# A change to a kernel

A Trainium2 kernel in Tile for eight cores. Each change is traced through the code before it is run; then its result is given, and at the end why.

## The inputs

From the reference program:

~~~python
kernel_name = 'mk_adj_resnorm_d2_adj_128_c4e846'
def setup_float32(seed: int = 0):
    np.random.seed(seed)
    _w = jnp.asarray
    def _rec_inputs():
        import jax
        import jax.numpy as jnp
        _gk = jax.random.key(0)
        x = -0.0003929 + 0.9999 * jax.random.normal(jax.random.fold_in(_gk, 1), (16, 1024, 128), jnp.float32)
        _a = jax.random.bernoulli(jax.random.fold_in(_gk, 2), 0.015625, (1024, 1024))
        _a = jnp.logical_or(_a, jnp.swapaxes(_a, -1, -2))
        _a = jnp.logical_or(_a, jnp.eye(1024, dtype=bool))
        _af = _a.astype(jnp.float32)
        _af = _af * jax.random.uniform(jax.random.fold_in(_gk, 3), (1024, 1024), jnp.float32, 0.05, 0.00012207)
        adj = _af
        return x, adj
    x, adj = _rec_inputs()
    def _L0_gnn_setup():
        import jax, jax.numpy as jnp
        import numpy as np
        key = jax.random.key(0)
        k1, k2, k3, k4 = jax.random.split(key, 4)
        B, N, F_in, F_out = (16, 8192, 128, 128)
        x = jax.random.normal(k1, (B, N, F_in), dtype=jnp.float32)
        adj = jax.random.uniform(k2, (N, N), dtype=jnp.float32) / N
        stdv = 1.0 / np.sqrt(F_in)
        weight = jax.random.uniform(k3, (F_in, F_out), dtype=jnp.float32, minval=-stdv, maxval=stdv)
        bias = jax.random.uniform(k4, (F_out,), dtype=jnp.float32, minval=-stdv, maxval=stdv)
        return {'x': x, 'adj': adj, 'weight': weight, 'bias': bias}
    _L0_gnn_all = _L0_gnn_setup()
    _L0_gnn_in = {k: v for k, v in _L0_gnn_all.items() if k in ('weight', 'bias', )}
    del _L0_gnn_all
    def _L1_gnn_setup():
        import jax, jax.numpy as jnp
        import numpy as np
        B, N, D = (32, 1024, 128)
        TIME_STEP = 5
        key = jax.random.key(0)
        ks = jax.random.split(key, 12)
        s2 = 1.0 / np.sqrt(2 * D)
        s1 = 1.0 / np.sqrt(D)
        return {'input': jax.random.normal(ks[0], (B, N, D), jnp.float32), 'in_matrix': jax.random.uniform(ks[1], (N, N), jnp.float32), 'out_matrix': jax.random.uniform(ks[2], (N, N), jnp.float32), 'w3_w': jax.random.normal(ks[3], (D, 2 * D), jnp.float32) * s2, 'w3_b': jnp.zeros((D,), jnp.float32), 'u3_w': jax.random.normal(ks[4], (D, D), jnp.float32) * s1, 'u3_b': jnp.zeros((D,), jnp.float32), 'w4_w': jax.random.normal(ks[5], (D, 2 * D), jnp.float32) * s2, 'w4_b': jnp.zeros((D,), jnp.float32), 'w5_w': jax.random.normal(ks[6], (D, 2 * D), jnp.float32) * s2, 'w5_b': jnp.zeros((D,), jnp.float32), 'u5_w': jax.random.normal(ks[7], (D, D), jnp.float32) * s1, 'u5_b': jnp.zeros((D,), jnp.float32), 'time_step': TIME_STEP}
    _L1_gnn_all = _L1_gnn_setup()
    _L1_gnn_in = {k: v for k, v in _L1_gnn_all.items() if k in ('w3_w', 'w3_b', 'u3_w', 'u3_b', 'w4_w', 'w4_b', 'w5_w', 'w5_b', 'u5_w', 'u5_b', )}
    del _L1_gnn_all
    return {
        "x": x,
        "adj": adj,
        "L0_gnn_weight": _L0_gnn_in["weight"],
        "L0_gnn_bias": _L0_gnn_in["bias"],
        "L1_gnn_w3_w": _L1_gnn_in["w3_w"],
        "L1_gnn_w3_b": _L1_gnn_in["w3_b"],
        "L1_gnn_u3_w": _L1_gnn_in["u3_w"],
        "L1_gnn_u3_b": _L1_gnn_in["u3_b"],
        "L1_gnn_w4_w": _L1_gnn_in["w4_w"],
        "L1_gnn_w4_b": _L1_gnn_in["w4_b"],
        "L1_gnn_w5_w": _L1_gnn_in["w5_w"],
        "L1_gnn_w5_b": _L1_gnn_in["w5_b"],
        "L1_gnn_u5_w": _L1_gnn_in["u5_w"],
        "L1_gnn_u5_b": _L1_gnn_in["u5_b"],
    }
def setup_inputs():
    return {k: jnp.asarray(v).astype(jnp.bfloat16) for k, v in setup_float32(0).items()}
~~~

## The kernel

This version passes the check below.

~~~python
import concourse.bass as bass
from concourse import mybir
from concourse.kernels.custom_comms.operand import get_peer_info
from concourse.libnrt import PhysicalAddress, logical_to_physical_core_id
from concourse.masks import make_identity
BF16 = mybir.dt.bfloat16
F32 = mybir.dt.float32
ACTF = mybir.ActivationFunctionType
ALU = mybir.AluOpType
ET = mybir.EngineType
N = 1024
D = 128
KB = 8
STEPS = 5
EPS = 1e-5
def rank_address(arm, rank):
    logical = arm.logical - arm.logical % 8 + rank
    return PhysicalAddress.from_phys(logical_to_physical_core_id(logical, arm.node_id_4), node_id=arm.node_id_4)
def input_shard_spec():
    return {"x": (("core_a", "core_b", "hbm"), None, None)}
def kernel(tc, ins, outs):
    nc = tc.nc
    out = outs[0]
    x = ins["x"]
    with (
        tc.sbuf_pool(name="const", bufs=1) as const,
        tc.sbuf_pool(name="work", bufs=2) as work,
        tc.sbuf_pool(name="state", bufs=1) as state,
        tc.psum_pool(name="pbig", bufs=3) as pbig,
        tc.psum_pool(name="prz", bufs=2) as prz,
        tc.psum_pool(name="phv", bufs=2) as phv,
        tc.psum_pool(name="ptr", bufs=1) as ptr,
    ):
        adjT = [const.tile([128, KB, 512], BF16, name=f"adjT{j}") for j in range(2)]
        xs = [const.tile([128, KB, D], BF16, name=f"x{b}") for b in range(2)]
        def load_adj(i):
            nc.sync.dma_start_transpose(out=adjT[i // 2][:, :, (i % 2) * 256 : (i % 2 + 1) * 256], in_=ins["adj"][i * 256 : (i + 1) * 256, :])
        w0 = const.tile([128, D], BF16, name="w0")
        brow = const.tile([1, D], BF16, name="brow")
        wsb = {}
        for k in ("w3_w", "w4_w", "w5_w", "u3_w", "u5_w"):
            wsb[k] = const.tile([128, 256 if k[0] == "w" else 128], BF16, name=k)
        load_adj(0)
        nc.sync.dma_start(out=xs[0][:], in_=x[0].rearrange("(k p) d -> p k d", p=128))
        load_adj(1)
        nc.scalar.dma_start(out=w0[:], in_=ins["L0_gnn_weight"][:, :])
        nc.scalar.dma_start(out=brow[:], in_=ins["L0_gnn_bias"].rearrange("(o d) -> o d", o=1))
        load_adj(2)
        nc.sync.dma_start(out=xs[1][:], in_=x[1].rearrange("(k p) d -> p k d", p=128))
        load_adj(3)
        for k in ("w3_w", "w4_w", "w5_w", "u3_w", "u5_w"):
            nc.sync.dma_start(out=wsb[k][:], in_=ins["L1_gnn_" + k][:, :])
        bcol = {}
        for k in ("w3_b", "w4_b", "w5_b", "u3_b", "u5_b"):
            t = const.tile([128, 1], BF16, name=k)
            nc.sync.dma_start(out=t[:], in_=ins["L1_gnn_" + k].rearrange("(p o) -> p o", o=1))
            bcol[k] = t
        ident = const.tile([128, 128], BF16, name="ident")
        make_identity(nc, ident[:])
        nident = const.tile([128, 128], BF16, name="nident")
        nc.vector.tensor_scalar(nident[:], ident[:], -1.0, None, op0=ALU.mult)
        ones = const.tile([1, 128], BF16, name="ones")
        nc.vector.memset(ones[:], 1.0)
        brow4 = const.tile([1, 4, D], BF16, name="brow4")
        for i in range(4):
            nc.vector.tensor_copy(brow4[:, i, :], brow[:])
        eps = const.tile([128, 1], F32, name="eps")
        nc.vector.memset(eps[:], EPS)
        neghalf = const.tile([128, 8], F32, name="neghalf")
        nc.vector.memset(neghalf[:], -0.5)
        center = const.tile([128, 128], BF16, name="center")
        nc.vector.tensor_scalar(center[:], ident[:], 1.0 / D, None, op0=ALU.subtract)
        bz = const.tile([128, 1], F32, name="bz")
        nc.gpsimd.tensor_add(bz[:], bcol["w3_b"][:], bcol["u3_b"][:])
        br = const.tile([128, 1], F32, name="br")
        nc.gpsimd.tensor_add(br[:], bcol["w4_b"][:], bcol["u3_b"][:])
        bh = const.tile([128, 1], F32, name="bh")
        nc.gpsimd.tensor_add(bh[:], bcol["w5_b"][:], bcol["u5_b"][:])
        wT = const.tile([128, 5, 128], BF16, name="wT")
        def prep_weights():
            pw = prz.tile([128, 512], F32, name="rz")
            pw2 = prz.tile([128, 512], F32, name="rz")
            def grp(dst, terms):
                for i, (ap, rhs) in enumerate(terms):
                    nc.tensor.matmul(dst, lhsT=ap, rhs=rhs[:], start=(i == 0), stop=(i == len(terms) - 1))
            w3, w4, w5 = wsb["w3_w"], wsb["w4_w"], wsb["w5_w"]
            grp(pw[:, 0:128], [(w4[:, 0:128], ident), (w4[:, 128:256], ident)])
            grp(pw[:, 128:256], [(w3[:, 0:128], ident), (w3[:, 128:256], ident), (w4[:, 0:128], nident), (w4[:, 128:256], nident)])
            grp(pw[:, 256:384], [(w5[:, 0:128], ident), (w5[:, 128:256], ident)])
            grp(pw2[:, 0:128], [(wsb["u3_w"][:], ident)])
            grp(pw2[:, 128:256], [(wsb["u5_w"][:], ident)])
            nc.scalar.activation(wT[:, 0:3, :], pw[:, 0:384].rearrange("p (a d) -> p a d", a=3), ACTF.Copy)
            nc.scalar.activation(wT[:, 3:5, :], pw2[:, 0:256].rearrange("p (a d) -> p a d", a=2), ACTF.Copy)
        W4T, WDT, W5T, U3T, U5T = [wT[:, i, :] for i in range(5)]
        hN0 = [state.tile([128, KB, D], BF16, name=f"hN0_{b}") for b in range(2)]
        hN = [[state.tile([128, KB, D], BF16, name=f"hN_{b}_{i}") for i in range(2)] for b in range(2)]
        hT0 = [[state.tile([128, 512], BF16, name=f"hT0_{b}_{j}") for j in range(2)] for b in range(2)]
        curN = [hN0[0], hN0[1]]
        curT = [[hT0[b][j] for j in range(2)] for b in range(2)]
        def mm_adj(ps, src, j, ks):
            for k in ks:
                nc.tensor.matmul(ps[:], lhsT=src[:, k, :], rhs=adjT[j][:, k, :], start=(k == 0), stop=(k == KB - 1))
        wz = const.tile([128, 512], BF16, name="wz")
        nc.vector.memset(wz[:], 0.0)
        def warm(n):
            pw = phv.tile([128, 512], F32, name="hv")
            for _ in range(n):
                nc.tensor.matmul(pw[:], lhsT=wz[:, :128], rhs=wz[:], start=True, stop=True)
        L = {}
        def s1(b, j, h):
            if h == 0:
                py = pbig.tile([128, 512], F32, name="big")
                L[b, j] = dict(py=py, yT=work.tile([128, 512], BF16, name="yT"))
            py, yT = L[b, j]["py"], L[b, j]["yT"]
            sl = slice(256 * h, 256 * h + 256)
            for k in range(KB):
                nc.tensor.matmul(py[:, sl], lhsT=xs[b][:, k, :], rhs=adjT[j][:, k, sl], start=(k == 0), stop=(k == KB - 1))
        def ycopy(b, j):
            py, yT = L[b, j]["py"], L[b, j]["yT"]
            for h in range(2):
                sl = slice(256 * h, 256 * h + 256)
                nc.scalar.activation(yT[:, sl], py[:, sl], ACTF.Copy)
        def s2a(b, j):
            ps = prz.tile([128, 4, 128], F32, name="rz") if b == 0 else phv.tile([128, 4, 128], F32, name="hv")
            L[b, j]["ps"] = ps
            nc.tensor.matmul(ps[:], lhsT=ident[:], rhs=xs[b][:, 4 * j : 4 * j + 4, :], start=True, stop=False)
        def s2b(b, j):
            ps, yT = L[b, j]["ps"], L[b, j]["yT"]
            for i in range(4):
                nc.tensor.matmul(ps[:, i, :], lhsT=yT[:, i * 128 : (i + 1) * 128], rhs=w0[:], start=False, stop=False, skip_group_check=True)
            nc.tensor.matmul(ps[:], lhsT=ones[:], rhs=brow4[:], start=False, stop=True)
        def stats(b, j):
            ps = L[b, j]["ps"]
            st = work.tile([128, 4, 6], F32, name="st")
            ag = work.tile([128, 4, 2], F32, name="ag")
            rs = work.tile([128, 4], F32, name="rs")
            for i in reversed(range(4)):
                nc.vector.bn_stats(st[:, i, :], ps[:, i, :])
            for i in reversed(range(4)):
                nc.vector.bn_aggr(ag[:, i, :], st[:, i, :])
            if (b, j) == (1, 1):
                nc.gpsimd.tensor_scalar(rs[:], ag[:, :, 1], EPS, None, op0=ALU.add)
                nc.gpsimd.tensor_tensor(rs[:], rs[:], neghalf[:, :4], op=ALU.pow)
            else:
                nc.scalar.activation(rs[:], ag[:, :, 1], ACTF.Sqrt, bias=eps[:])
            L[b, j].update(ag=ag, rs=rs)
        def norm(b, j):
            ps, ag, rs = L[b, j]["ps"], L[b, j]["ag"], L[b, j]["rs"]
            nb = work.tile([128, 4], F32, name="nb")
            if (b, j) != (1, 1):
                nc.vector.reciprocal(rs[:], rs[:])
            nc.vector.scalar_tensor_tensor(nb[:], ag[:, :, 0], -1.0, rs[:], op0=ALU.mult, op1=ALU.mult)
            for i in range(4):
                dst = hN0[b][:, 4 * j + i, :]
                if i < 2:
                    nc.scalar.activation(dst, ps[:, i, :], ACTF.Identity, bias=nb[:, i : i + 1], scale=rs[:, i : i + 1])
                else:
                    nc.vector.tensor_scalar(dst, ps[:, i, :], rs[:, i : i + 1], nb[:, i : i + 1], op0=ALU.mult, op1=ALU.add)
        def s3(b, j):
            pt = ptr.tile([128, 512], BF16, name="tr")
            for i in range(4):
                nc.tensor.transpose(pt[:, i * 128 : (i + 1) * 128], hN0[b][:, 4 * j + i, :], ident[:])
            nc.vector.tensor_copy(hT0[b][j][:], pt[:])
        mT = [[None, None], [None, None]]
        padj = [[None, None], [None, None]]
        def adj_part(b, j, half, ks=None):
            ks = ks or range(4 * half, 4 * half + 4)
            if ks[0] == 0:
                padj[b][j] = pbig.tile([128, 512], F32, name="big")
            mm_adj(padj[b][j], curN[b], j, ks)
            if ks[-1] == KB - 1:
                mT[b][j] = work.tile([128, 512], BF16, name=f"mT{j}")
                if j == 0:
                    nc.scalar.activation(mT[b][j][:], padj[b][j][:], ACTF.Copy)
                else:
                    nc.vector.tensor_copy(mT[b][j][:], padj[b][j][:])
        G = {}
        def g1(b, j, lo=0, w=512):
            prz_t = prz.tile([128, 512], F32, name="rz")
            sl = slice(lo, lo + w)
            nc.tensor.matmul(prz_t[:, :w], lhsT=U3T, rhs=curT[b][j][:, sl], start=True, stop=False)
            nc.tensor.matmul(prz_t[:, :w], lhsT=W4T, rhs=mT[b][j][:, sl], start=False, stop=True)
            r = work.tile([128, 512], BF16, name=f"r{j}")
            nc.scalar.activation(r[:, :w], prz_t[:, :w], ACTF.Sigmoid, bias=br[:])
            G[b, j, lo] = dict(rz=prz_t, r=r)
        def g2(b, j, lo=0, w=512):
            g = G[b, j, lo]
            sl = slice(lo, lo + w)
            nc.tensor.matmul(g["rz"][:, :w], lhsT=WDT, rhs=mT[b][j][:, sl], start=False, stop=True, skip_group_check=True)
            z = work.tile([128, 512], BF16, name=f"z{j}")
            rh = work.tile([128, 512], BF16, name=f"rh{j}")
            nc.vector.tensor_mul(rh[:, :w], g["r"][:, :w], curT[b][j][:, sl])
            nc.scalar.activation(z[:, :w], g["rz"][:, :w], ACTF.Sigmoid, bias=bz[:])
            hv = phv.tile([128, 512], F32, name="hv")
            nc.tensor.matmul(hv[:, :w], lhsT=W5T, rhs=mT[b][j][:, sl], start=True, stop=False)
            g.update(z=z, rh=rh, hv=hv)
        def g3(b, j, lo=0, w=512):
            g = G[b, j, lo]
            sl = slice(lo, lo + w)
            nc.tensor.matmul(g["hv"][:, :w], lhsT=U5T, rhs=g["rh"][:, :w], start=False, stop=True)
            hvs = work.tile([128, 512], BF16, name=f"hvs{j}")
            nc.scalar.activation(hvs[:, :w], g["hv"][:, :w], ACTF.Tanh, bias=bh[:])
            d = work.tile([128, 512], BF16, name=f"d{j}")
            nc.vector.tensor_sub(d[:, :w], hvs[:, :w], curT[b][j][:, sl])
            nc.vector.tensor_mul(d[:, :w], g["z"][:, :w], d[:, :w])
            hn = work.tile([128, 512], BF16, name=f"hT_{b}_{j}")
            nc.vector.tensor_add(hn[:, :w], curT[b][j][:, sl], d[:, :w])
            g["hn"] = hn
        def g4(b, j, t):
            g = G[b, j, 0]
            pt = ptr.tile([128, 4, 128], BF16, name="tr")
            for i in range(4):
                nc.tensor.transpose(pt[:, i, :], g["hn"][:, i * 128 : (i + 1) * 128], ident[:])
            nc.vector.tensor_copy(hN[b][t % 2][:, 4 * j : 4 * j + 4, :], pt[:])
            curT[b][j] = g["hn"]
        everys = [state.tile([128, 8, 256], BF16, name=f"every{c}") for c in range(8)]
        E = {}
        def tail_adj(p, b, j, lo, w, half):
            if half == 0:
                E[p + "pb"] = pbig.tile([128, 512], F32, name="big")
            for k in range(4 * half, 4 * half + 4):
                nc.tensor.matmul(E[p + "pb"][:, :w], lhsT=curN[b][:, k, :], rhs=adjT[j][:, k, lo : lo + w], start=(k == 0), stop=(k == KB - 1))
        def tail_copy(p, b, j, lo, w, eng):
            if w == 512 or (b, j, w) not in E:
                E[(b, j, w)] = mT[b][j] = work.tile([128, 512], BF16, name=f"mT{j}")
            dst, src = mT[b][j][:, lo : lo + w], E[p + "pb"][:, :w]
            if eng == "A":
                nc.scalar.activation(dst, src, ACTF.Copy)
            else:
                nc.vector.tensor_copy(dst, src)
        def tail_gate(p, b, j, lo, w, what, t):
            last = t == STEPS - 1
            sl = slice(lo, lo + w)
            def sb(n):
                return state.tile([128, w], BF16, name=p + n) if last else work.tile([128, 512], BF16, name=f"{n}{j}")
            if what in ("g1", "w5") and p + "h" not in E:
                E[p + "h"], E[p + "m"] = curT[b][j], mT[b][j]
            if what == "g1":
                E[p + "rz"] = prz.tile([128, 512], F32, name="rz")
            h, m = E[p + "h"][:, sl], E[p + "m"][:, sl]
            if what == "g1":
                nc.tensor.matmul(E[p + "rz"][:, :w], lhsT=U3T, rhs=h, start=True, stop=False)
                nc.tensor.matmul(E[p + "rz"][:, :w], lhsT=W4T, rhs=m, start=False, stop=True)
            elif what == "ra":
                E[p + "r"] = sb("r")
                nc.scalar.activation(E[p + "r"][:], E[p + "rz"][:, :w], ACTF.Sigmoid, bias=br[:])
            elif what == "wd":
                nc.tensor.matmul(E[p + "rz"][:, :w], lhsT=WDT, rhs=m, start=False, stop=True, skip_group_check=True)
            elif what == "za":
                E[p + "z"] = sb("z")
                nc.scalar.activation(E[p + "z"][:], E[p + "rz"][:, :w], ACTF.Sigmoid, bias=bz[:])
            elif what == "rh":
                E[p + "rh"] = sb("rh")
                nc.vector.tensor_mul(E[p + "rh"][:], E[p + "r"][:], h)
            elif what == "w5":
                E[p + "hv"] = phv.tile([128, 512], F32, name="hv")
                nc.tensor.matmul(E[p + "hv"][:, :w], lhsT=W5T, rhs=m, start=True, stop=False)
            elif what == "u5":
                nc.tensor.matmul(E[p + "hv"][:, :w], lhsT=U5T, rhs=E[p + "rh"][:], start=False, stop=True)
            elif what == "ta":
                E[p + "hvs"] = sb("hvs")
                nc.scalar.activation(E[p + "hvs"][:], E[p + "hv"][:, :w], ACTF.Tanh, bias=bh[:])
            elif what == "ds":
                E[p + "d"] = sb("d")
                nc.vector.tensor_sub(E[p + "d"][:], E[p + "hvs"][:], h)
            elif what == "dm":
                nc.vector.tensor_mul(E[p + "d"][:], E[p + "z"][:], E[p + "d"][:])
            elif what == "da":
                hn = work.tile([128, 512], BF16, name=f"hT_{b}_{j}")
                nc.vector.tensor_add(hn[:], h, E[p + "d"][:])
                curT[b][j] = hn
        def tail_turn(p, b, j, t, what):
            if what == "tp":
                E[p + "tr"] = ptr.tile([128, 4, 128], BF16, name="tr")
                for i in range(4):
                    nc.tensor.transpose(E[p + "tr"][:, i, :], curT[b][j][:, i * 128 : (i + 1) * 128], ident[:])
            else:
                nc.vector.tensor_copy(hN[b][t % 2][:, 4 * j : 4 * j + 4, :], E[p + "tr"][:])
                curN[b] = hN[b][t % 2]
        def tail_norm(c, g, b, j, lo, off, what):
            p = f"N{c}_"
            every = everys[c]
            src = every[:, 0, :]
            if what == "mm":
                pool = dict(big=pbig, rz=prz, hv=phv, tr=ptr)[NORM_POOLS[c]]
                ps = E[p + "ps"] = pool.tile([128, 4, 128], F32, name=NORM_POOLS[c])
                terms = [(curT[b][j], lo), (hT0[b][j], lo), (E[g + "d"], off)]
                for i in range(2):
                    for n, (t, o) in enumerate(terms):
                        nc.tensor.matmul(ps[:, i, :], lhsT=t[:, o + i : o + 256 : 2], rhs=center[:], start=(n == 0), stop=(n == 2))
                E[p + "ag"] = state.tile([128, 2, 2], F32, name=p + "ag")
                E[p + "rs"] = state.tile([128, 2], F32, name=p + "rs")
                return
            ps, ag, rs = E[p + "ps"], E[p + "ag"], E[p + "rs"]
            if what == "sq":
                sq = work.tile([128, 128], BF16, name="sq")
                nc.scalar.activation(sq[:], ps[:, 0, :], ACTF.Square, scale=D**-0.5, accum_out=ag[:, 0, 1:2])
            elif what == "bn":
                E[p + "st"] = state.tile([128, 6], F32, name=p + "st")
                nc.vector.bn_stats(E[p + "st"][:], ps[:, 1, :])
            elif what == "ag":
                nc.vector.bn_aggr(ag[:, 1, :], E[p + "st"][:])
            elif what == "pa":
                if c < POOL_NORMS:
                    nc.gpsimd.tensor_scalar(rs[:], ag[:, :, 1], EPS, None, op0=ALU.add)
                else:
                    nc.scalar.activation(rs[:], ag[:, :, 1], ACTF.Sqrt, bias=eps[:])
            elif what == "pw":
                if c < POOL_NORMS:
                    nc.gpsimd.tensor_tensor(rs[:], rs[:], neghalf[:, :2], op=ALU.pow)
                else:
                    nc.vector.reciprocal(rs[:], rs[:])
            elif what == "nm":
                nc.vector.tensor_mul(src.rearrange("p (k d) -> p k d", d=D), ps[:, :2, :], rs[:].unsqueeze(2).broadcast_to([128, 2, 128]))
            elif what == "sd":
                rows = slice(512 * j + lo, 512 * j + lo + 256)
                for arm in tc.SwitchCoreId([ET.Pool, ET.SP]):
                    r = arm.logical % 8
                    root = rank_address(arm, 0)
                    if r != 0:
                        to = get_peer_info(arm.pa, root)
                        tcc.remote_dma(every[:, r, :], src, remote_sem=tcc.sems[c], pid=to.peer_pid, routing_id=to.peer_routing_id, dma_engine_mask=to.peer_dma_mask)
                    else:
                        total = sum(get_peer_info(rank_address(arm, q), root).peer_dma_mask.bit_count() for q in range(1, 8))
                        tcc.wait_entry_barrier(synchronizes=[])
                        tcc.wait_inc(tcc.sems[c], total, acquire=[every[:, 1:, :]])
                        o = out.rearrange("(r b) n d -> b r n d", b=2)[b, :, rows, :]
                        nc.sync.dma_start(out=o.rearrange("r (p k) d -> p r (k d)", p=128), in_=every[:])
        GATES = {
            "A0": (0, 0, 0, 512, 3), "A1": (0, 1, 0, 512, 3), "B0": (1, 0, 0, 512, 3), "B1": (1, 1, 0, 512, 3),
            "LA0": (0, 0, 0, 512, 4), "LA1": (0, 1, 0, 512, 4), "LB0": (1, 0, 0, 512, 4),
            "LB10": (1, 1, 0, 256, 4), "LB11": (1, 1, 256, 256, 4),
        }
        PRODUCTS = {
            "Bj0": (1, 0, 0, 512), "Bj1": (1, 1, 0, 512), "Aj0": (0, 0, 0, 512), "Aj1": (0, 1, 0, 512),
            "LBj0": (1, 0, 0, 512), "LBj10": (1, 1, 0, 256), "LBj11": (1, 1, 256, 256),
        }
        NORMS = [
            ("LA0_", 0, 0, 0, 0), ("LA0_", 0, 0, 256, 256), ("LA1_", 0, 1, 0, 0), ("LA1_", 0, 1, 256, 256),
            ("LB0_", 1, 0, 0, 0), ("LB0_", 1, 0, 256, 256), ("LB10_", 1, 1, 0, 0), ("LB11_", 1, 1, 256, 0),
        ]
        NORM_POOLS = ["tr", "big", "tr", "big", "hv", "big", "big", "big"]
        POOL_NORMS = 6
        def tail_op(name, eng, pend):
            p, what = name.rsplit("_", 1) if "_" in name else ("", name)
            if what == "tbl":
                nc.scalar.activation(scr[:], eps[:], ACTF.Sqrt)
            elif p == "B1p":
                tail_turn(p, pend[0], pend[1], pend[2], what)
            elif p[0] == "N":
                tail_norm(int(p[1:]), *NORMS[int(p[1:])], what)
            elif p in PRODUCTS:
                b, j, lo, w = PRODUCTS[p]
                if what == "mc":
                    tail_copy(p + "_", b, j, lo, w, eng)
                else:
                    tail_adj(p + "_", b, j, lo, w, int(what[1]))
            elif what in ("tp", "tc"):
                b, j, lo, w, t = GATES[p]
                tail_turn(p + "_", b, j, t, what)
            else:
                b, j, lo, w, t = GATES[p]
                tail_gate(p + "_", b, j, lo, w, what, t)
        TAIL = """
            A0_g1:P A0_w5:P A0_ra:A A1_g1:P A1_w5:P A0_rh:V A1_ra:A A0_wd:P A0_u5:P A0_za:A Bj0_a0:P A1_rh:V A0_ta:A A1_u5:P A0_ds:V B1p_tp:P A1_ta:A
            A1_wd:P A0_dm:V Bj1_a0:P B1p_tc:V A1_za:A A1_ds:V A1_dm:V Bj0_a1:P A0_da:V A1_da:V A0_tp:P Bj0_mc:A Bj1_a1:P A0_tc:V Aj0_a0:P Bj1_mc:V
            A1_tp:P B0_g1:P A1_tc:V B1_g1:P B0_ra:A Aj0_a1:P B1_ra:A B0_rh:V B1_rh:V B0_w5:P Aj0_mc:A B0_u5:P B0_wd:P B0_ta:A Aj1_a0:P B0_za:A B0_ds:V
            B1_w5:P B0_dm:V LA0_g1:P B0_da:V B1_u5:P LA0_ra:A B1_wd:P Aj1_a1:P B1_ta:A LA0_rh:V B1_za:A B1_ds:V LA0_w5:P Aj1_mc:V LA0_u5:P B0_tp:P
            LA0_ta:A LA0_wd:P B1_dm:V LA1_g1:P B0_tc:V LA0_za:A B1_da:V LBj0_a0:P LA0_ds:V LA1_ra:A LA0_dm:V LA1_rh:V B1_tp:P LA1_w5:P B1_tc:V
            LA1_u5:P LBj0_a1:P LA1_ta:A LA1_ds:V N0_mm:P LBj0_mc:A LA1_wd:P N0_bn:V N1_mm:P N0_sq:A N0_ag:V LA1_za:A LB0_g1:P N0_pa:G N1_bn:V N0_pw:G
            N1_sq:A N1_ag:V LB0_w5:P LA1_dm:V LB0_ra:A LBj10_a0:P N1_pa:G N0_nm:V N1_pw:G N3_mm:P LB0_rh:V N2_mm:P N3_bn:V N3_sq:A N0_sd:G N1_nm:V
            LB0_u5:P N2_sq:A LB0_wd:P N2_bn:V LB0_ta:A LBj11_a0:P N2_ag:V N3_ag:V N2_pa:G LB0_za:A LBj10_a1:P N1_sd:G LB0_ds:V N2_pw:G LBj11_a1:P
            LB0_dm:V LBj10_mc:V N3_pa:G N4_mm:P N2_nm:V N3_pw:G LB10_g1:P LBj11_mc:V N4_sq:A N5_mm:P N4_bn:V LB10_ra:A N2_sd:G N3_nm:V LB11_g1:P
            N5_sq:A LB10_w5:P N4_ag:V LB10_rh:V LB11_ra:A N4_pa:G N5_bn:V LB10_u5:P N4_pw:G N5_ag:V LB11_wd:P LB11_rh:V LB10_ta:A LB10_wd:P N3_sd:G
            LB11_za:A N4_nm:V N5_pa:G LB10_za:A LB10_ds:V LB11_w5:P N5_pw:G LB11_u5:P LB10_dm:V LB11_ta:A N6_mm:P N4_sd:G N5_nm:V tbl:A LB11_ds:V
            LB11_dm:V N6_bn:V N7_mm:P N6_ag:V N5_sd:G N6_sq:A N7_bn:V N6_pa:A N7_sq:A N7_ag:V N6_pw:V N7_pa:A N6_nm:V N7_pw:V N6_sd:G N7_nm:V N7_sd:G
        """.split()
        with tc.collective(replica_groups=[list(range(8))], shared_outs=[e[:] for e in everys], sems=8) as tcc:
            with tc.manual_schedule(engines={ET.PE}):
                with tc.manual_schedule(engines={ET.Activation, ET.DVE}):
                    scr = const.tile([128, 1], F32, name="scr")
                    nc.scalar.activation(scr[:], eps[:], ACTF.Sqrt)
                    warm(11)
                    s1(0, 0, 0)
                    s1(0, 0, 1)
                    ycopy(0, 0)
                    s2a(0, 0)
                    s2b(0, 0)
                    stats(0, 0)
                    s1(0, 1, 0)
                    s1(1, 0, 0)
                    s1(1, 0, 1)
                    norm(0, 0)
                    ycopy(1, 0)
                    s2a(1, 0)
                    s1(0, 1, 1)
                    s2b(1, 0)
                    stats(1, 0)
                    ycopy(0, 1)
                    s2a(0, 1)
                    s3(0, 0)
                    s1(1, 1, 0)
                    s2b(0, 1)
                    s1(1, 1, 1)
                    norm(1, 0)
                    stats(0, 1)
                    ycopy(1, 1)
                    s2a(1, 1)
                    s3(1, 0)
                    adj_part(0, 0, 0)
                    s2b(1, 1)
                    norm(0, 1)
                    nc.scalar.activation(scr[:], eps[:], ACTF.Sigmoid)
                    stats(1, 1)
                    adj_part(0, 1, 0)
                    prep_weights()
                    s3(0, 1)
                    adj_part(0, 0, 1)
                    adj_part(0, 1, 1)
                    norm(1, 1)
                pend = None
                for ph in range(2 * STEPS - 4):
                    t, Y = ph // 2, ph % 2
                    X = 1 - Y
                    g1(Y, 0)
                    adj_part(X, 0, 0)
                    g2(Y, 0)
                    g1(Y, 1)
                    adj_part(X, 1, 0)
                    if pend:
                        g4(*pend)
                        curN[pend[0]] = hN[pend[0]][pend[2] % 2]
                    g3(Y, 0)
                    g2(Y, 1)
                    if ph == 0:
                        s3(1, 1)
                    adj_part(X, 0, 1)
                    g3(Y, 1)
                    adj_part(X, 1, 1, range(4, 6))
                    g4(Y, 0, t)
                    curN[Y] = hN[Y][t % 2]
                    adj_part(X, 1, 1, range(6, 8))
                    pend = (Y, 1, t)
            with tc.manual_schedule(engines={ET.PE, ET.Activation, ET.DVE, ET.Pool}):
                curT[pend[0]][pend[1]] = G[pend[0], pend[1], 0]["hn"]
                for op in TAIL:
                    name, eng = op.split(":")
                    tail_op(name, eng, pend)
~~~

## The check

Each version is built for the chip and then run in the instruction-level simulator with its race detector on. The run must end, and the outputs must be finite and agree with the reference within bounds. A version can fail by a data race, a semaphore race, a deadlock, NaN or inf, wrong values, a read of memory that it has not written, or a refusal by the build. The simulator fills memory that was never written with NaN and refuses most reads of bytes that still belong to an earlier tile. Tile gives a tile its slot at its first write; tiles of one tag take their slots in the order in which the code first writes them, while other ready work may be reordered; a deadlock over slots is found when the kernel is built.

## Change 1, to the kernel above

~~~diff
--- before.py
+++ after.py
@@ -77,20 +77,6 @@
         bh = const.tile([128, 1], F32, name="bh")
         nc.gpsimd.tensor_add(bh[:], bcol["w5_b"][:], bcol["u5_b"][:])
         wT = const.tile([128, 5, 128], BF16, name="wT")
-        def prep_weights():
-            pw = prz.tile([128, 512], F32, name="rz")
-            pw2 = prz.tile([128, 512], F32, name="rz")
-            def grp(dst, terms):
-                for i, (ap, rhs) in enumerate(terms):
-                    nc.tensor.matmul(dst, lhsT=ap, rhs=rhs[:], start=(i == 0), stop=(i == len(terms) - 1))
-            w3, w4, w5 = wsb["w3_w"], wsb["w4_w"], wsb["w5_w"]
-            grp(pw[:, 0:128], [(w4[:, 0:128], ident), (w4[:, 128:256], ident)])
-            grp(pw[:, 128:256], [(w3[:, 0:128], ident), (w3[:, 128:256], ident), (w4[:, 0:128], nident), (w4[:, 128:256], nident)])
-            grp(pw[:, 256:384], [(w5[:, 0:128], ident), (w5[:, 128:256], ident)])
-            grp(pw2[:, 0:128], [(wsb["u3_w"][:], ident)])
-            grp(pw2[:, 128:256], [(wsb["u5_w"][:], ident)])
-            nc.scalar.activation(wT[:, 0:3, :], pw[:, 0:384].rearrange("p (a d) -> p a d", a=3), ACTF.Copy)
-            nc.scalar.activation(wT[:, 3:5, :], pw2[:, 0:256].rearrange("p (a d) -> p a d", a=2), ACTF.Copy)
         W4T, WDT, W5T, U3T, U5T = [wT[:, i, :] for i in range(5)]
         hN0 = [state.tile([128, KB, D], BF16, name=f"hN0_{b}") for b in range(2)]
         hN = [[state.tile([128, KB, D], BF16, name=f"hN_{b}_{i}") for i in range(2)] for b in range(2)]
@@ -106,61 +92,6 @@
             pw = phv.tile([128, 512], F32, name="hv")
             for _ in range(n):
                 nc.tensor.matmul(pw[:], lhsT=wz[:, :128], rhs=wz[:], start=True, stop=True)
-        L = {}
-        def s1(b, j, h):
-            if h == 0:
-                py = pbig.tile([128, 512], F32, name="big")
-                L[b, j] = dict(py=py, yT=work.tile([128, 512], BF16, name="yT"))
-            py, yT = L[b, j]["py"], L[b, j]["yT"]
-            sl = slice(256 * h, 256 * h + 256)
-            for k in range(KB):
-                nc.tensor.matmul(py[:, sl], lhsT=xs[b][:, k, :], rhs=adjT[j][:, k, sl], start=(k == 0), stop=(k == KB - 1))
-        def ycopy(b, j):
-            py, yT = L[b, j]["py"], L[b, j]["yT"]
-            for h in range(2):
-                sl = slice(256 * h, 256 * h + 256)
-                nc.scalar.activation(yT[:, sl], py[:, sl], ACTF.Copy)
-        def s2a(b, j):
-            ps = prz.tile([128, 4, 128], F32, name="rz") if b == 0 else phv.tile([128, 4, 128], F32, name="hv")
-            L[b, j]["ps"] = ps
-            nc.tensor.matmul(ps[:], lhsT=ident[:], rhs=xs[b][:, 4 * j : 4 * j + 4, :], start=True, stop=False)
-        def s2b(b, j):
-            ps, yT = L[b, j]["ps"], L[b, j]["yT"]
-            for i in range(4):
-                nc.tensor.matmul(ps[:, i, :], lhsT=yT[:, i * 128 : (i + 1) * 128], rhs=w0[:], start=False, stop=False, skip_group_check=True)
-            nc.tensor.matmul(ps[:], lhsT=ones[:], rhs=brow4[:], start=False, stop=True)
-        def stats(b, j):
-            ps = L[b, j]["ps"]
-            st = work.tile([128, 4, 6], F32, name="st")
-            ag = work.tile([128, 4, 2], F32, name="ag")
-            rs = work.tile([128, 4], F32, name="rs")
-            for i in reversed(range(4)):
-                nc.vector.bn_stats(st[:, i, :], ps[:, i, :])
-            for i in reversed(range(4)):
-                nc.vector.bn_aggr(ag[:, i, :], st[:, i, :])
-            if (b, j) == (1, 1):
-                nc.gpsimd.tensor_scalar(rs[:], ag[:, :, 1], EPS, None, op0=ALU.add)
-                nc.gpsimd.tensor_tensor(rs[:], rs[:], neghalf[:, :4], op=ALU.pow)
-            else:
-                nc.scalar.activation(rs[:], ag[:, :, 1], ACTF.Sqrt, bias=eps[:])
-            L[b, j].update(ag=ag, rs=rs)
-        def norm(b, j):
-            ps, ag, rs = L[b, j]["ps"], L[b, j]["ag"], L[b, j]["rs"]
-            nb = work.tile([128, 4], F32, name="nb")
-            if (b, j) != (1, 1):
-                nc.vector.reciprocal(rs[:], rs[:])
-            nc.vector.scalar_tensor_tensor(nb[:], ag[:, :, 0], -1.0, rs[:], op0=ALU.mult, op1=ALU.mult)
-            for i in range(4):
-                dst = hN0[b][:, 4 * j + i, :]
-                if i < 2:
-                    nc.scalar.activation(dst, ps[:, i, :], ACTF.Identity, bias=nb[:, i : i + 1], scale=rs[:, i : i + 1])
-                else:
-                    nc.vector.tensor_scalar(dst, ps[:, i, :], rs[:, i : i + 1], nb[:, i : i + 1], op0=ALU.mult, op1=ALU.add)
-        def s3(b, j):
-            pt = ptr.tile([128, 512], BF16, name="tr")
-            for i in range(4):
-                nc.tensor.transpose(pt[:, i * 128 : (i + 1) * 128], hN0[b][:, 4 * j + i, :], ident[:])
-            nc.vector.tensor_copy(hT0[b][j][:], pt[:])
         mT = [[None, None], [None, None]]
         padj = [[None, None], [None, None]]
         def adj_part(b, j, half, ks=None):
@@ -215,11 +146,96 @@
             curT[b][j] = g["hn"]
         everys = [state.tile([128, 8, 256], BF16, name=f"every{c}") for c in range(8)]
         E = {}
-        def tail_adj(p, b, j, lo, w, half):
-            if half == 0:
+        POOLS = dict(big=pbig, rz=prz, hv=phv, tr=ptr)
+        def bank(key, shape=(128, 512)):
+            E[key] = POOLS[BANKS[key]].tile(list(shape), F32, name=BANKS[key])
+            return E[key]
+        def first(p, b, q, what, eng):
+            cols = slice(256 * q, 256 * q + 256)
+            half = slice(256 * (q % 2), 256 * (q % 2) + 256)
+            if what == "s1":
+                py = bank(p + "py")
+                for k in range(KB):
+                    nc.tensor.matmul(py[:, :256], lhsT=xs[b][:, k, :], rhs=adjT[q // 2][:, k, half], start=(k == 0), stop=(k == KB - 1))
+            elif what == "yc":
+                E[p + "yT"] = state.tile([128, 256], BF16, name=p + "yT")
+                if eng == "A":
+                    nc.scalar.activation(E[p + "yT"][:], E[p + "py"][:, :256], ACTF.Copy)
+                else:
+                    nc.vector.tensor_copy(E[p + "yT"][:], E[p + "py"][:, :256])
+            elif what == "sa":
+                ps = bank(p + "ps", (128, 4, 128))
+                nc.tensor.matmul(ps[:, :2, :], lhsT=ident[:], rhs=xs[b][:, 2 * q : 2 * q + 2, :], start=True, stop=False)
+            elif what == "sb":
+                ps = E[p + "ps"]
+                for i in range(2):
+                    nc.tensor.matmul(ps[:, i, :], lhsT=E[p + "yT"][:, i * 128 : (i + 1) * 128], rhs=w0[:], start=False, stop=False, skip_group_check=True)
+                nc.tensor.matmul(ps[:, :2, :], lhsT=ones[:], rhs=brow4[:, :2, :], start=False, stop=True)
+            elif what == "bn":
+                E[p + "st"] = state.tile([128, 2, 6], F32, name=p + "st")
+                for i in range(2):
+                    nc.vector.bn_stats(E[p + "st"][:, i, :], E[p + "ps"][:, i, :])
+            elif what == "ag":
+                E[p + "ag"] = state.tile([128, 2, 2], F32, name=p + "ag")
+                E[p + "rs"] = state.tile([128, 2], F32, name=p + "rs")
+                for i in range(2):
+                    nc.vector.bn_aggr(E[p + "ag"][:, i, :], E[p + "st"][:, i, :])
+            elif what == "sq":
+                if eng == "A":
+                    nc.scalar.activation(E[p + "rs"][:], E[p + "ag"][:, :, 1], ACTF.Sqrt, bias=eps[:])
+                else:
+                    nc.gpsimd.tensor_scalar(E[p + "rs"][:], E[p + "ag"][:, :, 1], EPS, None, op0=ALU.add)
+                    nc.gpsimd.tensor_tensor(E[p + "rs"][:], E[p + "rs"][:], neghalf[:, :2], op=ALU.pow)
+            elif what == "rc":
+                nc.vector.reciprocal(E[p + "rs"][:], E[p + "rs"][:])
+            elif what == "nb":
+                E[p + "nb"] = state.tile([128, 2], F32, name=p + "nb")
+                nc.vector.scalar_tensor_tensor(E[p + "nb"][:], E[p + "ag"][:, :, 0], -1.0, E[p + "rs"][:], op0=ALU.mult, op1=ALU.mult)
+            elif what in ("n0", "n1"):
+                i = int(what[1])
+                dst, src = hN0[b][:, 2 * q + i, :], E[p + "ps"][:, i, :]
+                scale, bias = E[p + "rs"][:, i : i + 1], E[p + "nb"][:, i : i + 1]
+                if eng == "A":
+                    nc.scalar.activation(dst, src, ACTF.Identity, bias=bias, scale=scale)
+                else:
+                    nc.vector.tensor_scalar(dst, src, scale, bias, op0=ALU.mult, op1=ALU.add)
+            elif what == "tp":
+                E[p + "tr"] = ptr.tile([128, 4, 128], BF16, name="tr")
+                for i in range(2):
+                    nc.tensor.transpose(E[p + "tr"][:, i, :], hN0[b][:, 2 * q + i, :], ident[:])
+            elif what == "tc":
+                dst, src = hT0[b][q // 2][:, half], E[p + "tr"][:, :2, :].rearrange("p k d -> p (k d)")
+                if eng == "A":
+                    nc.scalar.activation(dst, src, ACTF.Copy)
+                else:
+                    nc.vector.tensor_copy(dst, src)
+        def weights(what, eng):
+            groups = {
+                "1": [
+                    [("w4_w", 0, ident), ("w4_w", 1, ident)],
+                    [("w3_w", 0, ident), ("w3_w", 1, ident), ("w4_w", 0, nident), ("w4_w", 1, nident)],
+                    [("w5_w", 0, ident), ("w5_w", 1, ident)],
+                ],
+                "2": [[("u3_w", 0, ident)], [("u5_w", 0, ident)]],
+            }[what[1]]
+            n = len(groups)
+            if what[0] == "p":
+                pw = bank("pw" + what[1], (128, 4, 128))
+                for g, terms in enumerate(groups):
+                    for i, (name, h, rhs) in enumerate(terms):
+                        nc.tensor.matmul(pw[:, g, :], lhsT=wsb[name][:, 128 * h : 128 * h + 128], rhs=rhs[:], start=(i == 0), stop=(i == len(terms) - 1))
+            else:
+                dst, src = wT[:, (0 if what[1] == "1" else 3) :, :][:, :n, :], E["pw" + what[1]][:, :n, :]
+                if eng == "A":
+                    nc.scalar.activation(dst, src, ACTF.Copy)
+                else:
+                    nc.vector.tensor_copy(dst, src)
+        def tail_adj(p, b, j, lo, w, t, parts, i):
+            if i == 0:
                 E[p + "pb"] = pbig.tile([128, 512], F32, name="big")
-            for k in range(4 * half, 4 * half + 4):
-                nc.tensor.matmul(E[p + "pb"][:, :w], lhsT=curN[b][:, k, :], rhs=adjT[j][:, k, lo : lo + w], start=(k == 0), stop=(k == KB - 1))
+            src = hN0[b] if t < 0 else hN[b][t % 2]
+            for k in range(KB // parts * i, KB // parts * (i + 1)):
+                nc.tensor.matmul(E[p + "pb"][:, :w], lhsT=src[:, k, :], rhs=adjT[j][:, k, lo : lo + w], start=(k == 0), stop=(k == KB - 1))
         def tail_copy(p, b, j, lo, w, eng):
             if w == 512 or (b, j, w) not in E:
                 E[(b, j, w)] = mT[b][j] = work.tile([128, 512], BF16, name=f"mT{j}")
@@ -276,7 +292,6 @@
                     nc.tensor.transpose(E[p + "tr"][:, i, :], curT[b][j][:, i * 128 : (i + 1) * 128], ident[:])
             else:
                 nc.vector.tensor_copy(hN[b][t % 2][:, 4 * j : 4 * j + 4, :], E[p + "tr"][:])
-                curN[b] = hN[b][t % 2]
         def tail_norm(c, g, b, j, lo, off, what):
             p = f"N{c}_"
             every = everys[c]
@@ -331,9 +346,14 @@
             "LA0": (0, 0, 0, 512, 4), "LA1": (0, 1, 0, 512, 4), "LB0": (1, 0, 0, 512, 4),
             "LB10": (1, 1, 0, 256, 4), "LB11": (1, 1, 256, 256, 4),
         }
+        for b, n in enumerate("AB"):
+            for j in range(2):
+                GATES[f"h{n}{j}"] = (b, j, 0, 512, 0)
         PRODUCTS = {
-            "Bj0": (1, 0, 0, 512), "Bj1": (1, 1, 0, 512), "Aj0": (0, 0, 0, 512), "Aj1": (0, 1, 0, 512),
-            "LBj0": (1, 0, 0, 512), "LBj10": (1, 1, 0, 256), "LBj11": (1, 1, 256, 256),
+            "Bj0": (1, 0, 0, 512, 2, 2), "Bj1": (1, 1, 0, 512, 2, 2), "Aj0": (0, 0, 0, 512, 3, 2), "Aj1": (0, 1, 0, 512, 3, 2),
+            "LBj0": (1, 0, 0, 512, 3, 2), "LBj10": (1, 1, 0, 256, 3, 2), "LBj11": (1, 1, 256, 256, 3, 2),
+            "hAj0": (0, 0, 0, 512, -1, 4), "hAj1": (0, 1, 0, 512, -1, 4), "hBj0": (1, 0, 0, 512, -1, 4), "hBj1": (1, 1, 0, 512, -1, 4),
+            "gAj0": (0, 0, 0, 512, 0, 2), "gAj1": (0, 1, 0, 512, 0, 2),
         }
         NORMS = [
             ("LA0_", 0, 0, 0, 0), ("LA0_", 0, 0, 256, 256), ("LA1_", 0, 1, 0, 0), ("LA1_", 0, 1, 256, 256),
@@ -344,23 +364,47 @@
         def tail_op(name, eng, pend):
             p, what = name.rsplit("_", 1) if "_" in name else ("", name)
             if what == "tbl":
-                nc.scalar.activation(scr[:], eps[:], ACTF.Sqrt)
+                nc.scalar.activation(scr[:], eps[:], ACTF.Sigmoid if pend is None else ACTF.Sqrt)
+            elif not p:
+                weights(what, eng)
+            elif p[0] == "s":
+                first(p + "_", int(p[1]), int(p[2]), what, eng)
             elif p == "B1p":
                 tail_turn(p, pend[0], pend[1], pend[2], what)
             elif p[0] == "N":
                 tail_norm(int(p[1:]), *NORMS[int(p[1:])], what)
             elif p in PRODUCTS:
-                b, j, lo, w = PRODUCTS[p]
+                b, j, lo, w, t, parts = PRODUCTS[p]
                 if what == "mc":
                     tail_copy(p + "_", b, j, lo, w, eng)
                 else:
-                    tail_adj(p + "_", b, j, lo, w, int(what[1]))
+                    tail_adj(p + "_", b, j, lo, w, t, parts, int(what[1]))
             elif what in ("tp", "tc"):
                 b, j, lo, w, t = GATES[p]
                 tail_turn(p + "_", b, j, t, what)
             else:
                 b, j, lo, w, t = GATES[p]
                 tail_gate(p + "_", b, j, lo, w, what, t)
+        BANKS = {
+            "s00_py": "rz", "s00_ps": "hv", "s01_py": "hv", "s01_ps": "rz", "s02_py": "big", "s02_ps": "rz", "s03_py": "big", "s03_ps": "rz",
+            "s10_py": "big", "s10_ps": "big", "s11_py": "big", "s11_ps": "rz", "s12_py": "big", "s12_ps": "hv", "s13_py": "hv", "s13_ps": "rz", "pw1":
+            "hv", "pw2": "rz",
+        }
+        HEAD = """
+            s00_s1:P s01_sa:P s00_sa:P s00_yc:A s00_sb:P s02_sa:P s01_s1:P s00_bn:V s00_ag:V s00_sq:A s00_rc:V s01_yc:A s11_s1:P s00_nb:V s00_n0:V
+            s01_sb:P s11_yc:A s10_s1:P s01_bn:V s01_ag:V s01_sq:A s12_s1:P s01_rc:V s01_nb:V s01_n0:A s02_s1:P s12_yc:A s01_n1:A s10_yc:A s01_tp:P
+            s03_sa:P s02_yc:A s03_s1:P s01_tc:A s02_sb:P s03_yc:A s10_sa:P s10_sb:P s02_bn:V s00_n1:A s03_sb:P s13_s1:P s02_ag:V s03_bn:V s02_sq:A
+            s02_rc:V s03_ag:V s02_nb:V s10_bn:V s03_sq:A s00_tp:P s12_sa:P s13_yc:A s12_sb:P s10_ag:V s02_n1:A hAj0_a0:P s03_rc:V s03_nb:V s00_tc:A
+            s03_n1:V hAj0_a1:P s02_n0:A s12_bn:V s10_sq:A hAj0_a2:P s03_n0:V s10_rc:V p2:P s03_tp:P s10_nb:V hAj1_a0:P c2:A s10_n0:V s12_ag:V s10_n1:A
+            s11_sa:P s11_sb:P s12_sq:G s03_tc:A hBj0_a0:P s11_bn:V s10_tp:P hAj0_a3:P s11_ag:V s12_nb:V s11_sq:A s12_n0:V p1:P tbl:A s10_tc:V s11_rc:V
+            s02_tp:P s11_nb:V s13_sa:P s13_sb:P hAj1_a1:P s13_bn:V hAj0_mc:A hAj1_a2:P s13_ag:V s02_tc:A c1:V s13_sq:G hAj1_a3:P s12_n1:A s11_n0:A
+            hA0_w5:P s11_n1:A s12_tp:P hBj1_a0:P s13_nb:V s12_tc:V s13_n1:V hA0_g1:P hAj1_mc:V hBj0_a1:P hA0_ra:A hBj0_a2:P hA0_rh:V s11_tp:P hA1_w5:P
+            s11_tc:V hA0_u5:P s13_n0:V hA0_wd:P hA0_ta:A hBj1_a1:P hA0_za:A hBj1_a2:P hA0_ds:V hBj1_a3:P hA0_dm:V s13_tp:P hA1_g1:P hBj1_mc:V
+            hBj0_a3:P s13_tc:V hA1_ra:A hA0_da:V hB1_g1:P hBj0_mc:A hA1_rh:V hA1_wd:P hB1_w5:P hA1_za:A hA1_u5:P hA0_tp:P hA1_ta:A hB0_g1:P hA0_tc:V
+            gAj1_a0:P hA1_ds:V hB0_ra:A hA1_dm:V hB1_ra:A hA1_da:V gAj0_a0:P hB1_rh:V hB0_rh:V hA1_tp:P hB1_u5:P hA1_tc:V hB0_w5:P hB1_ta:A hB0_u5:P
+            hB0_wd:P hB0_ta:A gAj0_a1:P hB1_ds:V hB0_za:A hB0_ds:V gAj1_a1:P gAj0_mc:A hB0_dm:V hB0_da:V hB1_wd:P gAj1_mc:V hB0_tp:P hB1_za:A hB0_tc:V
+            hB1_dm:V hB1_da:V
+        """.split()
         TAIL = """
             A0_g1:P A0_w5:P A0_ra:A A1_g1:P A1_w5:P A0_rh:V A1_ra:A A0_wd:P A0_u5:P A0_za:A Bj0_a0:P A1_rh:V A0_ta:A A1_u5:P A0_ds:V B1p_tp:P A1_ta:A
             A1_wd:P A0_dm:V Bj1_a0:P B1p_tc:V A1_za:A A1_ds:V A1_dm:V Bj0_a1:P A0_da:V A1_da:V A0_tp:P Bj0_mc:A Bj1_a1:P A0_tc:V Aj0_a0:P Bj1_mc:V
@@ -375,74 +419,41 @@
             LB11_za:A N4_nm:V N5_pa:G LB10_za:A LB10_ds:V LB11_w5:P N5_pw:G LB11_u5:P LB10_dm:V LB11_ta:A N6_mm:P N4_sd:G N5_nm:V tbl:A LB11_ds:V
             LB11_dm:V N6_bn:V N7_mm:P N6_ag:V N5_sd:G N6_sq:A N7_bn:V N6_pa:A N7_sq:A N7_ag:V N6_pw:V N7_pa:A N6_nm:V N7_pw:V N6_sd:G N7_nm:V N7_sd:G
         """.split()
-        with tc.collective(replica_groups=[list(range(8))], shared_outs=[e[:] for e in everys], sems=8) as tcc:
-            with tc.manual_schedule(engines={ET.PE}):
-                with tc.manual_schedule(engines={ET.Activation, ET.DVE}):
-                    scr = const.tile([128, 1], F32, name="scr")
-                    nc.scalar.activation(scr[:], eps[:], ACTF.Sqrt)
-                    warm(11)
-                    s1(0, 0, 0)
-                    s1(0, 0, 1)
-                    ycopy(0, 0)
-                    s2a(0, 0)
-                    s2b(0, 0)
-                    stats(0, 0)
-                    s1(0, 1, 0)
-                    s1(1, 0, 0)
-                    s1(1, 0, 1)
-                    norm(0, 0)
-                    ycopy(1, 0)
-                    s2a(1, 0)
-                    s1(0, 1, 1)
-                    s2b(1, 0)
-                    stats(1, 0)
-                    ycopy(0, 1)
-                    s2a(0, 1)
-                    s3(0, 0)
-                    s1(1, 1, 0)
-                    s2b(0, 1)
-                    s1(1, 1, 1)
-                    norm(1, 0)
-                    stats(0, 1)
-                    ycopy(1, 1)
-                    s2a(1, 1)
-                    s3(1, 0)
-                    adj_part(0, 0, 0)
-                    s2b(1, 1)
-                    norm(0, 1)
-                    nc.scalar.activation(scr[:], eps[:], ACTF.Sigmoid)
-                    stats(1, 1)
-                    adj_part(0, 1, 0)
-                    prep_weights()
-                    s3(0, 1)
-                    adj_part(0, 0, 1)
-                    adj_part(0, 1, 1)
-                    norm(1, 1)
-                pend = None
-                for ph in range(2 * STEPS - 4):
-                    t, Y = ph // 2, ph % 2
-                    X = 1 - Y
-                    g1(Y, 0)
-                    adj_part(X, 0, 0)
-                    g2(Y, 0)
-                    g1(Y, 1)
-                    adj_part(X, 1, 0)
-                    if pend:
-                        g4(*pend)
-                        curN[pend[0]] = hN[pend[0]][pend[2] % 2]
-                    g3(Y, 0)
-                    g2(Y, 1)
-                    if ph == 0:
-                        s3(1, 1)
-                    adj_part(X, 0, 1)
-                    g3(Y, 1)
-                    adj_part(X, 1, 1, range(4, 6))
-                    g4(Y, 0, t)
-                    curN[Y] = hN[Y][t % 2]
-                    adj_part(X, 1, 1, range(6, 8))
-                    pend = (Y, 1, t)
-            with tc.manual_schedule(engines={ET.PE, ET.Activation, ET.DVE, ET.Pool}):
-                curT[pend[0]][pend[1]] = G[pend[0], pend[1], 0]["hn"]
-                for op in TAIL:
-                    name, eng = op.split(":")
-                    tail_op(name, eng, pend)
+        scr = const.tile([128, 1], F32, name="scr")
+        pend = None
+        with tc.manual_schedule(engines={ET.PE}):
+            warm(11)
+            with tc.manual_schedule(engines={ET.Activation, ET.DVE}):
+                nc.scalar.activation(scr[:], eps[:], ACTF.Sqrt)
+                for op in HEAD:
+                    tail_op(*op.split(":"), pend)
+            for b in range(2):
+                curN[b] = hN[b][0]
+            G[1, 1, 0] = dict(hn=curT[1][1])
+            pend = (1, 1, 0)
+            for ph in range(2, 2 * STEPS - 4):
+                t, Y = ph // 2, ph % 2
+                X = 1 - Y
+                g1(Y, 0)
+                adj_part(X, 0, 0)
+                g2(Y, 0)
+                g1(Y, 1)
+                adj_part(X, 1, 0)
+                g4(*pend)
+                curN[pend[0]] = hN[pend[0]][pend[2] % 2]
+                g3(Y, 0)
+                g2(Y, 1)
+                adj_part(X, 0, 1)
+                g3(Y, 1)
+                adj_part(X, 1, 1, range(4, 6))
+                g4(Y, 0, t)
+                curN[Y] = hN[Y][t % 2]
+                adj_part(X, 1, 1, range(6, 8))
+                pend = (Y, 1, t)
+        curT[1][1] = G[1, 1, 0]["hn"]
+        with (
+            tc.collective(replica_groups=[list(range(8))], shared_outs=[e[:] for e in everys], sems=8) as tcc,
+            tc.manual_schedule(engines={ET.PE, ET.Activation, ET.DVE, ET.Pool}),
+        ):
+            for op in TAIL:
+                tail_op(*op.split(":"), pend)
~~~

### Trace

1. Hunks in order.
 - `prep_weights` goes; `weights` replaces it, with banks from `BANKS`.
 - `s1` to `s3` go; `first` replaces them, in 256-column quarters q, with `state` tiles per quarter.
 - `tail_adj` takes `t, parts, i` and picks `hN0` or `hN[b][t % 2]`; `tail_turn` no longer sets `curN`.
 - `GATES` gains hA0 to hB1 with t=0; `PRODUCTS` gains t and parts.
 - `tail_op` dispatches the new names; `tbl` depends on `pend`.
 - `BANKS` and `HEAD` are new.
 - The main loop starts at ph=2, `G[1, 1, 0]` is seeded, and the collective encloses only TAIL.

2. Name dispatch. "p2" has no underscore, so p is empty and `weights` runs; "tbl" is caught earlier. "s00" goes to `first`, "hAj0" is in PRODUCTS, and "hA0" falls to GATES. All sixteen py/ps keys, pw1 and pw2 are in BANKS, and `scr`, `BANKS` and `HEAD` exist before the first call. For `tbl`, pend is None in HEAD (Sigmoid) and a tuple in TAIL (Sqrt). No name is left open.

3. Is each quarter complete? All eight have s1, yc, sa, sb, bn, ag, sq, nb, n0, n1, tp and tc. rc is missing for s12 and s13 only, and those are the two with `sq:G`, where `pow` with -0.5 already gives the inverse root. A second reciprocal would have been wrong; none exists. GpSimd reads `ag` and `neghalf` in SBUF, never PSUM, as the Trainium skill's PSUM page demands.

4. Indices. For q=3, adjT[1] columns 256 to 511 go into py[:, :256], xs chunks 6 and 7 into ps[:, :2], and the results into hN0 chunks 6 and 7 and hT0[b][1] columns 256 to 511. These match the old 4j+i for j=1, i=2,3. For q=0 they are chunks 0 and 1, columns 0 to 255.

5. PSUM bits. `sa` has start=True over ps[:, :2]; `sb` accumulates on the same columns, and the rest of the bank is unread. In `weights`, each group in the pw1 bank closes before the next one's start=True; the Trainium skill's PSUM page says that clears bits, not data, so finished groups survive. Every gate `wd` follows its `ra` in HEAD, so r is read before the z difference is added: hA0, hA1, hB0 and hB1 all hold this order.

6. rz slots (2). Order: py00, ps01, ps02, ps03, pw2, ps11, ps13, hA0, hA1, hB1, hB0.
 - ps02 needs py00 free: `s00_yc` precedes. ps03 needs ps01: `s01_n1` precedes.
 - pw2 needs ps02: `s02_n0` precedes. ps11 needs ps03: `s03_n0` precedes. ps13 needs pw2: `c2` precedes.
 - hA0_g1 needs ps11: `s11_n1` is listed before it. hA1_g1 needs ps13: `s13_n0` precedes. hB1_g1 needs hA0: `hA0_za` precedes. hB0_g1 needs hA1: `hA1_za` precedes.

7. hv slots (2). Order: warm, ps00, py01, py13, ps12, pw1, hA0, hA1, hB1, hB0. py01 reuses warm's slot, which no later op touches. py13 reuses py01's (`s01_yc`). ps12 needs ps00: `s00_n1` is earlier. pw1 needs py13: `s13_yc`. hA0_w5 and hA1_w5 need ps12 and pw1: `s12_n1` and `c1` precede both. hB1_w5 follows `hA0_ta`, and hB0_w5 follows `hA1_ta`.

8. big slots (3). Order: py11, py10, py12, py02, py03, ps10, hAj0, hAj1, hBj0, hBj1, gAj1, gAj0. py02 follows `s11_yc`, and py03 follows the yc of both py10 and py12. At hAj1_a0 the live tiles are ps10, hAj0 and hAj1, exactly three. hBj0_a0 needs ps10 free: `s10_n0` and `s10_n1` precede. hBj1_a0 needs hAj0: `hAj0_mc` precedes. gAj1_a0 follows `hAj1_mc`, `hBj1_mc` and `hBj0_mc`. No first write waits on a later list entry.

9. tr slot (1). The sequence of tp is s01, s00, s03, s10, s02, s12, s11, s13, hA0, hA1, hB0, and each tp comes after the previous tc in the list. Work tags with two buffers: r, z, rh, hvs and d have two users per j in HEAD. mT0's third tile (`gAj0_mc`) needs the first freed, and hA0's w5, g1 and wd are all earlier; the same holds for mT1 with hA1. Since every dependence points backwards in one list, Activation, DVE and PE orders cannot form a cycle; GpSimd's two floating rs jobs depend only on earlier ag.

10. Are reads after writes in trace order?
 - hAj0_a0 reads chunks 0,1 after `s00_n0` and `s00_n1`; a1 after s01; a2 follows `s02_n0`; a3 follows both s03 writes.
 - hBj0_a1 follows s11's writes; hBj1_a1 too. hBj1_a3 follows `s13_n0`; hBj0_a3 is later.
 - hA0_w5 needs W5T: `c1` precedes. hA0_g1 needs hT0[0][0]: s00_tc and s01_tc precede. hA1 needs s02_tc and s03_tc, both before `hA1_w5` captures h. hB1_g1 follows s12_tc and s13_tc; hB0_g1 follows s10_tc and s11_tc.
 - gAj1_a0 reads hN[0][0] chunks 0 to 3 after `hA0_tc`; both a1 parts come after `hA1_tc`.

11. Hand-over into the loop. The old state after ph=1 was: mT[0] from hN[0][0], hN[1][0] chunks 0 to 3 turned, and pend (1,1,0). HEAD leaves exactly this: gAj0_mc, gAj1_mc, hB0_tc, and `hB1_da` sets curT[1][1], copied into `G[1, 1, 0]`. At ph=2, `adj_part(1, 0, 0)` reads chunks 0 to 3 only; `g4(*pend)` writes chunks 4 to 7 before `adj_part(X, 0, 1)`. At ph=3, g1(1,1) overwrites the seeded entry after its use. The last trip, ph=5, leaves pend (1,1,2).

12. TAIL sources. Could a fixed t choose the wrong buffer? Bj uses t=2, hence hN[1][0], which B1p_tc fills by pend's t=2 before Bj0_a1. Aj uses t=3, hN[0][1], written by A0/A1 with t=3. LBj uses hN[1][1], from B0/B1. Dropping `curN` in `tail_turn` therefore leaves no reader, since `tail_norm` does not use it.

13. Collective. Only TAIL touches `everys`, and each has its own state tag, so nothing earlier shares those bytes. The root's `wait_entry_barrier` and `wait_inc` with its total are unchanged. How the senders are held until the root is ready is not in the printed lines; the same calls lie inside the block as before.

14. Eight 512-byte yT tiles and small statistics tiles for each quarter are new; all listed tiles sum to far less than the Trainium skill's roughly 208 KiB for SBUF. The new copies from PSUM run on Activation or DVE with one PSUM input, and writes to PSUM stay with PE.

15. Weighing. No fault was found. The riskiest access is `hA0_g1`'s first write into the rz slot of ps11, closed by `s11_n1:A` listed before it; next is the seeded `G[1, 1, 0]`, closed by `hB1_da`. The remaining doubt is the later entry of the collective. The forecast is that the version passes.

Verdict before the run: it passes the check (chance of passing: 90 in 100).

### Result

The version passed the check.

## Why change 1 passed

A near version deadlocked:

~~~text
concourse.bass_interp.DeadlockException: Deadlock detected!
Tile yT_313 (needed by I-314, InstActivation from kernel.py::163) is waiting for a slot of tag 'yT' (without tag= or offset=, a tile's tag is its name) of pool 'work' (bufs=2); all of that tag's slots are held by yT_269, yT_310.
If the tiles on a line above must be live at the same time, raise bufs= for their tag or give some of them another tag.
Core 0, ins I-321, InstActivation from kernel.py::163 deadlocked waiting for instruction I-314, InstActivation from kernel.py::163 to start in instruction I-321
[cut]
~~~

From that version to this one:

~~~diff
--- before.py
+++ after.py
@@ -159,5 +159,5 @@
                     nc.tensor.matmul(py[:, :256], lhsT=xs[b][:, k, :], rhs=adjT[q // 2][:, k, half], start=(k == 0), stop=(k == KB - 1))
             elif what == "yc":
-                E[p + "yT"] = work.tile([128, 256], BF16, name="yT")
+                E[p + "yT"] = state.tile([128, 256], BF16, name=p + "yT")
                 if eng == "A":
                     nc.scalar.activation(E[p + "yT"][:], E[p + "py"][:, :256], ACTF.Copy)
@@ -173,5 +173,5 @@
                 nc.tensor.matmul(ps[:, :2, :], lhsT=ones[:], rhs=brow4[:, :2, :], start=False, stop=True)
             elif what == "bn":
-                E[p + "st"] = work.tile([128, 2, 6], F32, name="st")
+                E[p + "st"] = state.tile([128, 2, 6], F32, name=p + "st")
                 for i in range(2):
                     nc.vector.bn_stats(E[p + "st"][:, i, :], E[p + "ps"][:, i, :])
~~~

The weakest place is the life of the `yT` tiles. HEAD makes them in the order s00, s01, s11, s12, s10, s02, s03, s13, but `sb` reads them in the order s00, s01, s02, s10, s03, s12, s11, s13. When `s10_yc:A` writes its tile, s11 and s12 still await `s11_sb` and `s12_sb`, so three are live; at `s02_yc:A` four are.

The line `E[p + "yT"] = state.tile([128, 256], BF16, name=p + "yT")` gives each quarter its own tag, so no `yT` write waits for a slot. The second hunk does the same for `st`, whose two slots were already enough: in HEAD each quarter's `ag` comes before the next quarter's `bn`.

The near version drew them from `work` under one tag, `yT`, with bufs=2. Its message says yT_313, needed by I-314, waits while yT_269 and yT_310 hold both slots. These are likely the tiles of s10, s11 and s12; the message does not name the quarters. The slot frees only after `s11_sb` or `s12_sb`. Both lie on PE behind `s10_sb`, which needs the refused tile, so the ring closes. I-321, on the same source line and waiting for I-314 to start, is likely `s02_yc`.

The deciding rule comes from the check's text and the message: a tile takes its slot at its first write, and a tag with two slots holds two live tiles.

On a chip. No chip run of this version is shown, and a pass in the simulator leaves that open.

The trace in hindsight. The forecast was right. Steps 6 to 9 decided it: each PSUM tag's order of first writes, set against the reads that free the banks, holds on recount. The trace left one gap: it never took up the life of `yT`. Step 1 mentions `state` tiles per quarter and step 14 counts eight 512-byte `yT` tiles, but no step says that up to four are live at once and that one tag with two slots is therefore too few. Step 15 ranked the rz slot of ps11 first instead. Step 13 left open how senders are held until the root is ready, which rests on lines not printed. The pass settles, for the simulator only, the doubt about entering the collective later.

To carry over. When a hand-written order replaces one in which each tile was read soon after its write, list first writes and last reads for every tag, SBUF as well as PSUM, and compare the largest number live with the tag's slots.
